# A change to a kernel

A Trainium2 kernel in raw Bass. Each change is traced through the code before it is run; then its result is given, and at the end why.

## The inputs

From the reference program:

~~~python
kernel_name = 'mk_dlrm_tower_d1_rec_r8_c3a659'
~~~

The reference program's inputs, by name, type and shape:

~~~text
dense_ctx: float32 [2048, 16]
ids: int32 [2048, 39]
tbl_0: float32 [1000, 16]
tbl_1: float32 [1250, 16]
tbl_2: float32 [12500, 16]
tbl_3: float32 [12500, 16]
tbl_4: float32 [125000, 16]
tbl_5: float32 [125000, 16]
tbl_6: float32 [1000, 16]
tbl_7: float32 [1000, 16]
tbl_8: float32 [1000, 16]
tbl_9: float32 [125000, 16]
tbl_10: float32 [125000, 16]
tbl_11: float32 [1250, 16]
tbl_12: float32 [1000, 16]
tbl_13: float32 [12500, 16]
tbl_14: float32 [1250, 16]
tbl_15: float32 [1250, 16]
tbl_16: float32 [12500, 16]
tbl_17: float32 [1000, 16]
tbl_18: float32 [1250, 16]
tbl_19: float32 [125000, 16]
tbl_20: float32 [1250, 16]
tbl_21: float32 [1000, 16]
tbl_22: float32 [125000, 16]
tbl_23: float32 [1000, 16]
tbl_24: float32 [125000, 16]
tbl_25: float32 [1000, 16]
tbl_26: float32 [1250, 16]
tbl_27: float32 [1000, 16]
tbl_28: float32 [1250, 16]
tbl_29: float32 [1250, 16]
tbl_30: float32 [1000, 16]
tbl_31: float32 [12500, 16]
tbl_32: float32 [125000, 16]
tbl_33: float32 [1250, 16]
tbl_34: float32 [125000, 16]
tbl_35: float32 [1250, 16]
tbl_36: float32 [1250, 16]
tbl_37: float32 [1000, 16]
tbl_38: float32 [1250, 16]
W_top1: float32 [272, 512]
b_top1: float32 [512]
W_top2: float32 [512, 256]
b_top2: float32 [256]
W_top3: float32 [256, 1]
L0_rec_W0: float32 [1521, 128]
L0_rec_W1: float32 [4992, 128]
~~~

## The kernel

This version passes the check below.

~~~python
import numpy as np
import concourse.bass as bass
from concourse import mybir
from contextlib import ExitStack
F32, F32R, BF16, I32 = mybir.dt.float32, mybir.dt.float32r, mybir.dt.bfloat16, mybir.dt.int32
ACT, ALU = mybir.ActivationFunctionType, mybir.AluOpType
BATCH, FIELDS, DIM = 2048, 39, 16
OUT = 128
DENSE, HID1, HID2 = 16, 512, 256
P = 128
TILE = 128
SUPER = 256
CHUNK = 32
COLS = CHUNK * DIM
N_SUPER = BATCH // SUPER
CHUNKS = SUPER // CHUNK
TILE_CHUNKS = TILE // CHUNK
PARTS = 3
ROWS = PARTS * FIELDS
ROTATIONS = ((0, 1, 6, 31, 0), (0, 2, 12, 23, 13), (0, 3, 7, 22))
SLOTS = 5
SLOT_DMAS = [16 * sum(u < len(r) for r in ROTATIONS) for u in range(SLOTS)]
SLOT_PAIRS = ((0, 1), (0, 2), (1, 2), (0, 3), (1, 3), (2, 3), (0, 4))
GROUPS = len(SLOT_PAIRS)
LAST_ROWS = 2 * FIELDS
SUBS = COLS // P
SUB_SAMPLES = P // DIM
MOMENTS = FIELDS + 1
TURN = DIM // 2
Z_BUFS = 4
HIGH_AHEAD = 2
MOMENTS_AT = 3
CIN2_STEP = -(-FIELDS // (GROUPS * (TILE_CHUNKS - 1)))
GATHERED = FIELDS * 16
def split_chunk(k, start):
    return k % TILE_CHUNKS == (2 if start and k < TILE_CHUNKS else 1)
def shared_uses(k, start, last):
    at = k % TILE_CHUNKS
    if start and k < TILE_CHUNKS:
        uses = {2: [(0, "base"), (2, "diag")], 3: [(0, "turn0"), (2, "turn1"), (4, "base"), (5, "diag")]}.get(at)
    else:
        uses = {2: [(0, "base"), (2, "diag"), (4, "turn0"), (6, "turn1")], 3: [(1, "base"), (3, "diag")]}.get(at)
    uses = uses or [(0, "base"), (2, "diag")]
    if last and k == CHUNKS - 1:
        uses = [u for u in uses if u[1] != "base"]
    if last and k >= TILE_CHUNKS:
        uses = [u for u in uses if "turn" not in u[1]]
    return uses
def group_rows(g):
    return ROWS if g < GROUPS - 1 else LAST_ROWS
def tower(nc, dense_t, ids, tables, pair_w, w1, w_top1a, w_top1b, b_top1, w_top2, b_top2, w_top3,
          select_const, ident_const, mask_const, out):
    ctx = ExitStack()
    with ctx:
        def sb(name, shape, dt=F32):
            return ctx.enter_context(nc.sbuf_tensor(name, shape, dt))
        def sem(name):
            return ctx.enter_context(nc.semaphore(name))
        pair_raw = sb("pair_raw", [ROWS, GROUPS, 2, OUT])
        w0_sb = sb("w0_sb", [ROWS, GROUPS, OUT])
        w0_high = sb("w0_high", [ROWS, GROUPS, OUT], F32R)
        w0_low = sb("w0_low", [ROWS, GROUPS, OUT], F32R)
        w1_sb = sb("w1_sb", [OUT, FIELDS, OUT])
        top1a_sb = sb("top1a_sb", [P, 2, HID1])
        top1b_sb = sb("top1b_sb", [DENSE, HID1])
        top2_sb = sb("top2_sb", [P, HID1 // P, HID2])
        top3_sb = sb("top3_sb", [P, HID2 // P])
        bias1_sb = sb("bias1_sb", [P, HID1 // P])
        bias2_sb = sb("bias2_sb", [P, HID2 // P])
        dense_sb = sb("dense_sb", [DENSE, BATCH])
        select_raw = sb("select_raw", [ROWS, ROWS])
        select_sb = sb("select_sb", [ROWS, ROWS], BF16)
        ident_raw = sb("ident_raw", [P, P])
        ident_sb = sb("ident_sb", [P, P], BF16)
        ident_f32 = ident_raw
        mask_sb = sb("mask_sb", [P, SUB_SAMPLES])
        ids_sb = sb("ids_sb", [P, 2 * N_SUPER + 2, FIELDS], I32)
        idx_sb = sb("idx_sb", [P, 2, 2, FIELDS], I32)
        emb = sb("emb", [P, 2, 2, FIELDS * DIM])
        rest = sb("rest", [P, FIELDS * DIM])
        parts = sb("parts", [P, PARTS, FIELDS * DIM], BF16)
        cols = sb("cols", [ROWS, 2, TILE * DIM], BF16)
        slots = sb("slots", [ROWS, 2, SLOTS, COLS])
        pairs = sb("pairs", [ROWS, Z_BUFS, COLS])
        pairs_high = sb("pairs_high", [ROWS, Z_BUFS, COLS], F32R)
        pairs_low = sb("pairs_low", [ROWS, Z_BUFS, COLS], F32R)
        x1_turned = sb("x1_turned", [OUT, COLS])
        x1_sb = sb("x1_sb", [P, 2, SUBS * OUT])
        diag = sb("diag", [P, 2, SUBS, SUB_SAMPLES, MOMENTS])
        moments = sb("moments", [OUT, 2, MOMENTS, TILE])
        res_sb = sb("res_sb", [P, 2, SUPER])
        hid1_sb = sb("hid1_sb", [P, HID1 // P, SUPER])
        hid2_sb = sb("hid2_sb", [P, HID2 // P, SUPER])
        y_sb = sb("y_sb", [1, SUPER])
        waited = sb("waited", [1, 2])
        cin1_ps = [ctx.enter_context(nc.psum_tensor(f"cin1_ps{i}", [OUT, COLS], F32)) for i in range(2)]
        x1_ps = ctx.enter_context(nc.psum_tensor("x1_ps", [P, SUBS * OUT], F32))
        cin2_ps = ctx.enter_context(nc.psum_tensor("cin2_ps", [OUT, TILE], F32))
        mom_ps = [ctx.enter_context(nc.psum_tensor(f"mom_ps{i}", [P, 512], F32)) for i in range(2)]
        misc_ps = ctx.enter_context(nc.psum_tensor("misc_ps", [P, 512], F32))
        top_ps = ctx.enter_context(nc.psum_tensor("top_ps", [P, 2, SUPER], F32))
        turn_ps = misc_ps[:, :].bitcast(BF16).rearrange("p (d b) -> p d b", b=TILE)
        MOM = SUB_SAMPLES * MOMENTS
        ids_loaded, idx_ready = sem("ids_loaded"), sem("idx_ready")
        gathered = [sem(f"gathered{t}") for t in range(2)]
        sel_loaded, pair_loaded, w1_loaded, top_loaded = (
            sem("sel_loaded"), sem("pair_loaded"), sem("w1_loaded"), sem("top_loaded"))
        waited_ready = sem("waited_ready")
        const_ready, ones_ready, w0_ready = sem("const_ready"), sem("ones_ready"), sem("w0_ready")
        high_done, rest_done, middle_done, split_done = (
            sem("high_done"), sem("rest_done"), sem("middle_done"), sem("split_done"))
        turned, cols_done = sem("turned"), sem("cols_done")
        base_sel, base_done = sem("base_sel"), sem("base_done")
        slot_loaded = [[sem(f"slot_loaded{b}_{u}") for u in range(SLOTS)] for b in range(2)]
        pairs_done, pairs_used = sem("pairs_done"), sem("pairs_used")
        pairs_rounded, pairs_split = sem("pairs_rounded"), sem("pairs_split")
        cin1_done, x1_turn, x1_done = sem("cin1_done"), sem("x1_turn"), sem("x1_done")
        diag_sel, diag_done = sem("diag_sel"), sem("diag_done")
        mom_sum, mom_done = sem("mom_sum"), sem("mom_done")
        cin2_sum, res_done = sem("cin2_sum"), sem("res_done")
        hid1_sum, hid1_done = sem("hid1_sum"), sem("hid1_done")
        hid2_sum, hid2_done = sem("hid2_sum"), sem("hid2_done")
        y_sum, y_done, y_stored = sem("y_sum"), sem("y_done"), sem("y_stored")
        def at_least(eng, semaphore, value):
            if not isinstance(value, int) or value > 0:
                eng.wait_ge(semaphore, value)
        def over_superblocks(eng, one):
            one(0)
            with eng.Fori(1, N_SUPER - 1) as sb_i:
                one(sb_i)
            one(N_SUPER - 1)
        def is_last(s):
            return isinstance(s, int) and s == N_SUPER - 1
        block = ctx.enter_context(nc.Block())
        @block.sync
        def _(sp):
            def rotate(c, k):
                sp.wait_ge(base_done, c + 1)
                b = k % 2
                for u in range(1, SLOTS):
                    for j in range(PARTS):
                        if u < len(ROTATIONS[j]):
                            r = ROTATIONS[j][u]
                            sp.dma_start(slots[j * FIELDS:(j + 1) * FIELDS, b, u, :],
                                         slots[r:r + FIELDS, b, 0, :]).then_inc(slot_loaded[b][u], 16)
            sp.dma_start(ids_sb[:, :, :], ids).then_inc(ids_loaded, 16)
            sp.dma_start(select_raw[:, :], select_const).then_inc(sel_loaded, 16)
            sp.dma_start(ident_raw[:, :], ident_const).then_inc(sel_loaded, 16)
            sp.dma_start(mask_sb[:, :], mask_const).then_inc(sel_loaded, 16)
            sp.dma_start(pair_raw[:, :, :, :], pair_w).then_inc(pair_loaded, 16)
            sp.dma_start(w1_sb[:, :, :], w1).then_inc(w1_loaded, 16)
            for dst, src in ((top1a_sb, w_top1a), (top1b_sb, w_top1b), (top2_sb, w_top2),
                             (top3_sb, w_top3), (bias1_sb, b_top1), (bias2_sb, b_top2),
                             (dense_sb, dense_t)):
                sp.dma_start(dst.ap(), src).then_inc(top_loaded, 16)
            def store_y(s):
                at_least(sp, y_done, s + 1)
                sp.dma_start(out[bass.ds(s * SUPER, SUPER), :].rearrange("b o -> o b"),
                             y_sb[:, :]).then_inc(y_stored, 16)
            rotate(0, 0)
            def superblock(s):
                start = isinstance(s, int) and s == 0
                for k in range(CHUNKS):
                    if not (is_last(s) and k == CHUNKS - 1):
                        rotate(CHUNKS * s + k + 1, (k + 1) % CHUNKS)
                    if k == CHUNKS - 1 and not start:
                        store_y(s - 1)
            over_superblocks(sp, superblock)
            store_y(N_SUPER - 1)
            sp.wait_ge(y_stored, 16 * N_SUPER)
        @block.gpsimd
        def _(pool):
            nc.gpsimd.memset(diag[:, 0], 0.0).then_inc(ones_ready, 1)
            nc.gpsimd.memset(diag[:, 1], 0.0).then_inc(ones_ready, 1)
            def superblock(s, b):
                for t in range(2):
                    for f in range(FIELDS):
                        pool.indirect_dma_start(
                            out=emb[:, b, t, f * DIM:(f + 1) * DIM], out_offset=None, in_=tables[f],
                            in_offset=bass.IndirectOffsetOnAxis(ap=idx_sb[:, b, t, f:f + 1], axis=0),
                        ).then_inc(gathered[t], 16)
            def before_next(s):
                for t in range(2):
                    pool.wait_ge(gathered[t], GATHERED * (s + 1))
                pool.wait_ge(idx_ready, s + 2)
                at_least(pool, rest_done, 2 * s)
                pool.wait_ge(waited_ready, s + 1)
                nc.gpsimd.tensor_tensor(waited[:, 1:2], waited[:, 0:1], waited[:, 0:1], ALU.add).then_inc(waited_ready, 1)
            nc.gpsimd.memset(waited[:, :], 0.0).then_inc(waited_ready, 1)
            pool.wait_ge(waited_ready, 1)
            pool.wait_ge(idx_ready, 1)
            superblock(0, 0)
            before_next(0)
            with pool.Fori(0, N_SUPER // 2 - 1) as pair:
                superblock(2 * pair + 1, 1)
                before_next(2 * pair + 1)
                superblock(2 * pair + 2, 0)
                before_next(2 * pair + 2)
            superblock(N_SUPER - 1, 1)
        @block.scalar
        def _(act):
            act.wait_ge(sel_loaded, 48)
            nc.scalar.copy(select_sb[:, :], select_raw[:, :]).then_inc(const_ready, 1)
            nc.scalar.copy(ident_sb[:, :], ident_raw[:, :]).then_inc(const_ready, 1)
            def high_part(s, t):
                act.wait_ge(gathered[t], GATHERED * (s + 1))
                at_least(act, turned, 2 * (2 * s + t))
                nc.scalar.copy(parts[:, 0, :], emb[:, s % 2, t, :]).then_inc(high_done, 1)
            def middle_part(s, t):
                act.wait_ge(rest_done, 2 * s + t + 1)
                nc.scalar.copy(parts[:, 1, :], rest[:, :]).then_inc(middle_done, 1)
            def store_cols(s, t, half):
                act.wait_ge(turned, 2 * (2 * s + t) + half + 1)
                dst = cols[:, t, :].rearrange("p (b d) -> p b d", d=DIM)[:, :, half * TURN:(half + 1) * TURN]
                nc.scalar.copy(dst, turn_ps[:ROWS].rearrange("p d b -> p b d")).then_inc(cols_done, 1)
            def store_base(c, k):
                act.wait_ge(base_sel, c + 1)
                at_least(act, pairs_done, GROUPS * (c - 1))
                nc.scalar.copy(slots[:, k % 2, 0, :], misc_ps[:ROWS, :]).then_inc(base_done, 1)
            def round_pairs(c, k, g):
                n, r, b = GROUPS * c + g, group_rows(g), (GROUPS * k + g) % Z_BUFS
                act.wait_ge(pairs_done, n + 1)
                at_least(act, pairs_used, n + 1 - Z_BUFS)
                nc.scalar.copy(pairs_high[:r, b, :], pairs[:r, b, :]).then_inc(pairs_rounded, 1)
            def store_cin1(c, k):
                act.wait_ge(pairs_used, GROUPS * (c + 1))
                at_least(act, x1_turn, c)
                nc.scalar.copy(x1_turned[:, :], cin1_ps[k % 2][:, :]).then_inc(cin1_done, 1)
            def store_x1(c, k):
                act.wait_ge(x1_turn, c + 1)
                at_least(act, mom_sum, SUBS * (c - 1))
                nc.scalar.copy(x1_sb[:, k % 2, :], x1_ps[:, :]).then_inc(x1_done, 1)
            def store_moments(c, k, j):
                act.wait_ge(mom_sum, SUBS * c + j + 1)
                first = (k % TILE_CHUNKS * SUBS + j) * SUB_SAMPLES
                nc.scalar.copy(moments[:, k // TILE_CHUNKS, :, first:first + SUB_SAMPLES],
                               mom_ps[j % 2][:, :MOM].rearrange("p (b m) -> p m b", m=MOMENTS)).then_inc(mom_done, 1)
            def store_results(s, t):
                act.wait_ge(cin2_sum, 2 * s + t + 1)
                at_t = slice(t * TILE, (t + 1) * TILE)
                nc.scalar.copy(res_sb[:, 0, at_t], moments[:, t, FIELDS, :]).then_inc(res_done, 1)
                nc.scalar.copy(res_sb[:, 1, at_t], cin2_ps[:, :]).then_inc(res_done, 1)
            def hidden1(s, half):
                act.wait_ge(hid1_sum, 2 * s + half + 1)
                for j in range(2):
                    o = 2 * half + j
                    nc.scalar.activation(hid1_sb[:, o, :], top_ps[:, j, :], ACT.Relu,
                                         bias=bias1_sb[:, o:o + 1]).then_inc(hid1_done, 1)
            def hidden2(s):
                act.wait_ge(hid2_sum, s + 1)
                for j in range(HID2 // P):
                    nc.scalar.activation(hid2_sb[:, j, :], top_ps[:, j, :], ACT.Relu,
                                         bias=bias2_sb[:, j:j + 1]).then_inc(hid2_done, 1)
            def store_result(s):
                act.wait_ge(y_sum, s + 1)
                at_least(act, y_stored, 16 * s)
                nc.scalar.copy(y_sb[:, :], top_ps[0:1, 0, :]).then_inc(y_done, 1)
            TOP_STEPS = [lambda s: hidden1(s, 0), lambda s: hidden1(s, 1), hidden2, store_result]
            def superblock(s):
                first = isinstance(s, int) and s == 0
                for k in range(CHUNKS):
                    c = CHUNKS * s + k
                    before = not (first and k == 0)
                    split = split_chunk(k, first) and not (is_last(s) and k >= TILE_CHUNKS)
                    t = (k // TILE_CHUNKS + 1) % 2
                    s_t = s if t else s + 1
                    uses = dict(shared_uses(k, first, is_last(s)))
                    k1 = (k - 1) % CHUNKS
                    if before:
                        store_cin1(c - 1, k1)
                    for g in range(GROUPS):
                        ka, ga = divmod(GROUPS * k + g + HIGH_AHEAD, GROUPS)
                        if not (is_last(s) and ka == CHUNKS):
                            round_pairs(CHUNKS * s + ka, ka, ga)
                        if g == 1 and before:
                            store_x1(c - 1, k1)
                        use = uses.get(g)
                        if use == "base":
                            store_base(c + 1, k + 1)
                        elif use in ("turn0", "turn1"):
                            store_cols(s_t, t, int(use[-1]))
                        if g >= MOMENTS_AT and before:
                            store_moments(c - 1, k1, g - MOMENTS_AT)
                        if split and g == 2:
                            high_part(s_t, t)
                        if split and g == 4:
                            middle_part(s_t, t)
                    if k == TILE_CHUNKS - 1 and not first:
                        store_results(s - 1, 1)
                    if k == 2 * TILE_CHUNKS - 1:
                        store_results(s, 0)
                    if not first and k >= TILE_CHUNKS:
                        TOP_STEPS[k - TILE_CHUNKS](s - 1)
            high_part(0, 0)
            middle_part(0, 0)
            store_cols(0, 0, 0)
            store_cols(0, 0, 1)
            store_base(0, 0)
            act.wait_ge(w0_ready, 1)
            nc.scalar.copy(w0_high[:, :, :], w0_sb[:, :, :]).then_inc(w0_ready, 1)
            for g in range(HIGH_AHEAD):
                round_pairs(0, 0, g)
            act.wait_ge(top_loaded, 7 * 16)
            over_superblocks(act, superblock)
            c = N_SUPER * CHUNKS - 1
            store_cin1(c, CHUNKS - 1)
            store_x1(c, CHUNKS - 1)
            for j in range(SUBS):
                store_moments(c, CHUNKS - 1, j)
            store_results(N_SUPER - 1, 1)
            for step in TOP_STEPS:
                step(N_SUPER - 1)
        @block.vector
        def _(dve):
            def rest_part(s, t):
                dve.wait_ge(high_done, 2 * s + t + 1)
                nc.vector.tensor_tensor(rest[:, :], emb[:, s % 2, t, :], parts[:, 0, :], ALU.subtract).then_inc(rest_done, 1)
            def low_part(s, t):
                dve.wait_ge(middle_done, 2 * s + t + 1)
                nc.vector.tensor_tensor(parts[:, 2, :], rest[:, :], parts[:, 1, :], ALU.subtract).then_inc(split_done, 1)
            def multiply(s, k, g):
                c = CHUNKS * s + k
                n, nk = GROUPS * c + g, GROUPS * k + g
                a, b = SLOT_PAIRS[g]
                if g == 0:
                    dve.wait_ge(base_done, c + 1)
                if a == 0:
                    dve.wait_ge(slot_loaded[k % 2][b], SLOT_DMAS[b] * (CHUNKS // 2 * s + k // 2 + 1))
                at_least(dve, pairs_split, n + 1 - Z_BUFS)
                r = group_rows(g)
                nc.vector.tensor_tensor(pairs[:r, nk % Z_BUFS, :], slots[:r, k % 2, a, :], slots[:r, k % 2, b, :],
                                        ALU.mult).then_inc(pairs_done, 1)
            def low_pairs(c, k, g):
                n, r, b = GROUPS * c + g, group_rows(g), (GROUPS * k + g) % Z_BUFS
                dve.wait_ge(pairs_rounded, n + 1)
                at_least(dve, pairs_used, n + 1 - Z_BUFS)
                nc.vector.tensor_tensor(pairs_low[:r, b, :], pairs[:r, b, :], pairs_high[:r, b, :].bitcast(F32),
                                        ALU.subtract).then_inc(pairs_split, 1)
            def fill_diagonal(c, k):
                dve.wait_ge(diag_sel, c + 1)
                at_least(dve, mom_sum, SUBS * (c - 1))
                fields = misc_ps[:, :SUBS * FIELDS].rearrange("p (j m) -> p j m", m=FIELDS)
                shape = [P, SUBS, SUB_SAMPLES, FIELDS]
                nc.vector.tensor_tensor(
                    diag[:, k % 2, :, :, 0:FIELDS], fields.unsqueeze(2).to_broadcast(shape),
                    mask_sb[:, :].unsqueeze(1).unsqueeze(3).to_broadcast(shape), ALU.mult,
                ).then_inc(diag_done, 1)
            def take_indices(s, b):
                nc.vector.tensor_copy(idx_sb[:, b], ids_sb[:, bass.ds(2 * s, 2), :]).then_inc(idx_ready, 1)
            dve.wait_ge(ids_loaded, 16)
            take_indices(0, 0)
            take_indices(1, 1)
            dve.wait_ge(ones_ready, 2)
            dve.wait_ge(sel_loaded, 48)
            for b in range(2):
                nc.vector.tensor_copy(diag[:, b, :, :, FIELDS],
                                      mask_sb[:, :].unsqueeze(1).to_broadcast([P, SUBS, SUB_SAMPLES])).then_inc(ones_ready, 1)
            rest_part(0, 0)
            low_part(0, 0)
            dve.wait_ge(pair_loaded, 16)
            nc.vector.tensor_tensor(w0_sb[:, :, :], pair_raw[:, :, 0, :], pair_raw[:, :, 1, :], ALU.add).then_inc(w0_ready, 1)
            dve.wait_ge(w0_ready, 2)
            nc.vector.tensor_tensor(w0_low[:, :, :], w0_sb[:, :, :], w0_high[:, :, :].bitcast(F32),
                                    ALU.subtract).then_inc(w0_ready, 1)
            def superblock(s):
                first = isinstance(s, int) and s == 0
                for k in range(CHUNKS):
                    split = split_chunk(k, first) and not (is_last(s) and k >= TILE_CHUNKS)
                    t = (k // TILE_CHUNKS + 1) % 2
                    s_t = s if t else s + 1
                    c = CHUNKS * s + k
                    for g in range(GROUPS):
                        multiply(s, k, g)
                        if g:
                            low_pairs(c, k, g - 1)
                        elif not (first and k == 0):
                            low_pairs(c - 1, (k - 1) % CHUNKS, GROUPS - 1)
                        if split and g == 5:
                            rest_part(s_t, t)
                    fill_diagonal(c, k)
                    if split:
                        low_part(s_t, t)
                    if k == 3 and not is_last(s):
                        for tile in range(2):
                            dve.wait_ge(gathered[tile], GATHERED * (s + 1))
                        take_indices(s + 2, s % 2)
            over_superblocks(dve, superblock)
            low_pairs(N_SUPER * CHUNKS - 1, CHUNKS - 1, GROUPS - 1)
        @block.tensor
        def _(pe):
            mm = nc.tensor.matmul
            def turn(s, t, half):
                pe.wait_ge(split_done, 2 * s + t + 1)
                by_dim = parts[:, :, :].rearrange("p a (m d) -> p d (a m)", d=DIM)
                for i in range(TURN):
                    last = nc.tensor.transpose(turn_ps[:ROWS, i, :], by_dim[:, half * TURN + i, :], ident_sb[:, :])
                last.then_inc(turned, 1)
            def column_range(k):
                first = k % TILE_CHUNKS * COLS
                return cols[:, k // TILE_CHUNKS % 2, first:first + COLS]
            def select_base(c, k):
                mm(misc_ps[:ROWS, :], select_sb[:, :], column_range(k),
                   start=True, stop=True).then_inc(base_sel, 1)
            def select_diagonal(k):
                for j in range(SUBS):
                    last = mm(misc_ps[:, j * FIELDS:(j + 1) * FIELDS], column_range(k)[:, j * P:(j + 1) * P],
                              select_sb[:, 0:FIELDS], start=True, stop=True)
                last.then_inc(diag_sel, 1)
            def cin1(c, k, g):
                r, b = group_rows(g), (GROUPS * k + g) % Z_BUFS
                pe.wait_ge(pairs_split, GROUPS * c + g + 1)
                if g == 0:
                    at_least(pe, cin1_done, c - 1)
                for weights, products in ((w0_high, pairs_high), (w0_low, pairs_high), (w0_high, pairs_low)):
                    last = mm(cin1_ps[k % 2][:, :], weights[:r, g, :], products[:r, b, :],
                              start=(g == 0 and weights is w0_high and products is pairs_high),
                              stop=(g == GROUPS - 1 and products is pairs_low))
                last.then_inc(pairs_used, 1)
            def turn_x1(c):
                pe.wait_ge(cin1_done, c + 1)
                at_least(pe, x1_done, c)
                for j in range(SUBS):
                    last = nc.tensor.transpose(x1_ps[:, j * OUT:(j + 1) * OUT], x1_turned[:, j * P:(j + 1) * P],
                                               ident_f32[:, :])
                last.then_inc(x1_turn, 1)
            def sum_moments(c, k, j):
                if j == 0:
                    pe.wait_ge(x1_done, c + 1)
                    pe.wait_ge(diag_done, c + 1)
                at_least(pe, mom_done, SUBS * c + j - 1)
                mm(mom_ps[j % 2][:, :MOM], x1_sb[:, k % 2, j * OUT:(j + 1) * OUT], diag[:, k % 2, j, :, :],
                   start=True, stop=True).then_inc(mom_sum, 1)
            def cin2(s, t, fields):
                for m in fields:
                    if m == 0:
                        pe.wait_ge(mom_done, SUBS * TILE_CHUNKS * (2 * s + t + 1))
                        at_least(pe, res_done, 2 * (2 * s + t))
                    last = mm(cin2_ps[:, :], w1_sb[:, m, :], moments[:, t, m, :], start=(m == 0), stop=(m == FIELDS - 1))
                    if m == FIELDS - 1:
                        last.then_inc(cin2_sum, 1)
            def hidden1(s, half):
                if half:
                    pe.wait_ge(hid1_done, 4 * s + 2)
                else:
                    pe.wait_ge(res_done, 4 * (s + 1))
                    at_least(pe, y_done, s)
                for j in range(2):
                    o = (2 * half + j) * P
                    for i in range(2):
                        mm(top_ps[:, j, :], top1a_sb[:, i, o:o + P], res_sb[:, i, :], start=(i == 0), stop=False)
                    last = mm(top_ps[:, j, :], top1b_sb[:, o:o + P], dense_sb[:, bass.ds(s * SUPER, SUPER)],
                              start=False, stop=True)
                last.then_inc(hid1_sum, 1)
            def hidden2(s):
                pe.wait_ge(hid1_done, 4 * (s + 1))
                for j in range(HID2 // P):
                    for i in range(HID1 // P):
                        last = mm(top_ps[:, j, :], top2_sb[:, i, j * P:(j + 1) * P], hid1_sb[:, i, :],
                                  start=(i == 0), stop=(i == HID1 // P - 1))
                last.then_inc(hid2_sum, 1)
            def result(s):
                pe.wait_ge(hid2_done, 2 * (s + 1))
                for i in range(HID2 // P):
                    last = mm(top_ps[0:1, 0, :], top3_sb[:, i:i + 1], hid2_sb[:, i, :],
                              start=(i == 0), stop=(i == HID2 // P - 1))
                last.then_inc(y_sum, 1)
            TOP_STEPS = [lambda s: hidden1(s, 0), lambda s: hidden1(s, 1), hidden2, result]
            pe.wait_ge(const_ready, 2)
            turn(0, 0, 0)
            pe.wait_ge(cols_done, 1)
            turn(0, 0, 1)
            pe.wait_ge(cols_done, 2)
            select_base(0, 0)
            pe.wait_ge(w0_ready, 3)
            pe.wait_ge(ones_ready, 4)
            pe.wait_ge(w1_loaded, 16)
            pe.wait_ge(top_loaded, 7 * 16)
            def shared_use(s, k, use):
                first, last = isinstance(s, int) and s == 0, is_last(s)
                uses = [u for _, u in shared_uses(k, first, last)]
                c, t = CHUNKS * s + k, (k // TILE_CHUNKS + 1) % 2
                s_t = s if t else s + 1
                if use != uses[0]:
                    prior, kp = uses[uses.index(use) - 1], k
                elif first and k == 0:
                    prior, kp = "base", -1
                else:
                    prior, kp = shared_uses((k - 1) % CHUNKS, first, last and k > 0)[-1][1], k - 1
                if prior == "base":
                    pe.wait_ge(base_done, c - k + kp + 2)
                elif prior == "diag":
                    pe.wait_ge(diag_done, c - k + kp + 1)
                else:
                    tiles = 2 * s + k // TILE_CHUNKS + (1 if kp // TILE_CHUNKS == k // TILE_CHUNKS else 0)
                    pe.wait_ge(cols_done, 2 * tiles + int(prior[-1]) + 1)
                if use == "base":
                    if (k + 1) % TILE_CHUNKS == 0:
                        pe.wait_ge(cols_done, 2 * (2 * s + (k + 1) // TILE_CHUNKS + 1))
                    select_base(c + 1, (k + 1) % CHUNKS)
                elif use == "diag":
                    select_diagonal(k)
                else:
                    turn(s_t, t, int(use[-1]))
            def superblock(s):
                first = isinstance(s, int) and s == 0
                for k in range(CHUNKS):
                    c = CHUNKS * s + k
                    before = not (first and k == 0)
                    uses = dict(shared_uses(k, first, is_last(s)))
                    for g in range(GROUPS):
                        if g in uses:
                            shared_use(s, k, uses[g])
                        cin1(c, k, g)
                        if g == 1 and before:
                            turn_x1(c - 1)
                        if g >= MOMENTS_AT and before:
                            sum_moments(c - 1, (k - 1) % CHUNKS, g - MOMENTS_AT)
                        slot = (k % TILE_CHUNKS - 1) * GROUPS + g
                        if slot >= 0 and not (first and k < TILE_CHUNKS):
                            fields = range(slot * CIN2_STEP, min(FIELDS, (slot + 1) * CIN2_STEP))
                            if k < TILE_CHUNKS:
                                cin2(s - 1, 1, fields)
                            else:
                                cin2(s, 0, fields)
                    if not first and k >= TILE_CHUNKS:
                        TOP_STEPS[k - TILE_CHUNKS](s - 1)
            over_superblocks(pe, superblock)
            c = N_SUPER * CHUNKS - 1
            turn_x1(c)
            for j in range(SUBS):
                sum_moments(c, CHUNKS - 1, j)
            cin2(N_SUPER - 1, 1, range(FIELDS))
            for step in TOP_STEPS:
                step(N_SUPER - 1)
def select_constant():
    rows = np.arange(ROWS) % FIELDS
    return (rows[:, None] == rows[None, :]).astype(np.float32)
def pair_rows():
    j, m = np.divmod(np.arange(ROWS), FIELDS)
    turn = np.array([[r[u] if u < len(r) else -1 for u in range(SLOTS)] for r in ROTATIONS])
    a, b = np.array(SLOT_PAIRS).T
    x, y = ((m[:, None] + turn[j][:, i]) % FIELDS for i in (a, b))
    return x * FIELDS + y, y * FIELDS + x, x == y, (turn[j][:, a] < 0) | (turn[j][:, b] < 0)
def kernel(**inputs):
    import concourse.bacc as bacc
    from concourse.bass_utils import run_bass_kernel_spmd
    a = {k: np.ascontiguousarray(v) for k, v in inputs.items()}
    w0, rows = a["L0_rec_W0"], pair_rows()
    pair_w = np.stack([w0[rows[0]], w0[rows[1]]], axis=2)
    pair_w[rows[2], 1] = 0
    pair_w[rows[3]] = 0
    arrays = {
        "dense_t": a["dense_ctx"].T,
        "ids": np.pad(a["ids"], ((0, SUPER), (0, 0))).reshape(-1, TILE, FIELDS).transpose(1, 0, 2),
        **{f"tbl_{f}": a[f"tbl_{f}"] for f in range(FIELDS)},
        "pair_w": pair_w,
        "w1": a["L0_rec_W1"].reshape(FIELDS, OUT, OUT).transpose(1, 0, 2),
        "w_top1a": a["W_top1"][:2 * P].reshape(2, P, HID1).transpose(1, 0, 2),
        "w_top1b": a["W_top1"][2 * P:],
        "b_top1": a["b_top1"].reshape(HID1 // P, P).T,
        "w_top2": a["W_top2"].reshape(HID1 // P, P, HID2).transpose(1, 0, 2),
        "b_top2": a["b_top2"].reshape(HID2 // P, P).T,
        "w_top3": a["W_top3"][:, 0].reshape(HID2 // P, P).T,
        "select_const": select_constant(),
        "ident_const": np.eye(P, dtype=np.float32),
        "mask_const": (np.arange(P)[:, None] // DIM == np.arange(SUB_SAMPLES)).astype(np.float32),
    }
    arrays = {f"in_{k}": np.ascontiguousarray(v) for k, v in arrays.items()}
    nc = bacc.Bacc("TRN2", target_bir_lowering=False, num_devices=1)
    ap = {k[3:]: nc.dram_tensor(k, v.shape, mybir.dt.from_np(v.dtype), kind="ExternalInput").ap()
          for k, v in arrays.items()}
    out = nc.dram_tensor("out_y", (BATCH, 1), F32, kind="ExternalOutput").ap()
    tower(nc, ap["dense_t"], ap["ids"], [ap[f"tbl_{f}"] for f in range(FIELDS)], ap["pair_w"], ap["w1"],
          ap["w_top1a"], ap["w_top1b"], ap["b_top1"], ap["w_top2"], ap["b_top2"], ap["w_top3"],
          ap["select_const"], ap["ident_const"], ap["mask_const"], out)
    r = run_bass_kernel_spmd(nc, [arrays], core_ids=[0])
    return r.results[0]["out_y"]
~~~

## The check

Each version is built for the chip and then run in the instruction-level simulator with its race detector on. The run must end, and the outputs must be finite and agree with the reference within bounds. A version can fail by a data race, a semaphore race, a deadlock, NaN or inf, wrong values, a read of memory that it has not written, or a refusal by the build. The simulator fills memory that was never written with NaN and refuses most reads of bytes that still belong to an earlier tile. The race detector takes semaphore waits and drains, with what follows from them, as order. Queue order serves between TensorE's matmuls and transposes, except in the row-tile case below; on another engine it does not order a compute instruction's write after an earlier compute instruction's read, whatever the distance. It also counts as data races, when nothing orders them, two engines on one PSUM bank and 32-partition quadrant, reads included; two matmuls from different row tiles of one tiling mode into one bank and quadrant; and two Pool instructions in which different Q7 cores both read or both write the same 16 partitions, the cores being counted from each operand's start partition. A wait on an engine's compute instruction covers its earlier compute instructions. Most reads of SBUF or PSUM bytes last written under another tensor's name are refused, padding included.

## Change 1, to the kernel above

~~~diff
--- before.py
+++ after.py
@@ -27,9 +27,12 @@
 SUB_SAMPLES = P // DIM
 MOMENTS = FIELDS + 1
 TURN = DIM // 2
-Z_BUFS = 4
-HIGH_AHEAD = 2
+PAIR_BUFS = 4
+Z_BUFS = 7
+HIGH_AHEAD = 4
+LOW_LAG = 2
 MOMENTS_AT = 3
+TURN_X1_AT = 2
 CIN2_STEP = -(-FIELDS // (GROUPS * (TILE_CHUNKS - 1)))
 GATHERED = FIELDS * 16
 def split_chunk(k, start):
@@ -37,7 +40,7 @@
 def shared_uses(k, start, last):
     at = k % TILE_CHUNKS
     if start and k < TILE_CHUNKS:
-        uses = {2: [(0, "base"), (2, "diag")], 3: [(0, "turn0"), (2, "turn1"), (4, "base"), (5, "diag")]}.get(at)
+        uses = {2: [(0, "base"), (2, "diag")], 3: [(0, "turn0"), (1, "turn1"), (2, "base"), (4, "diag")]}.get(at)
     else:
         uses = {2: [(0, "base"), (2, "diag"), (4, "turn0"), (6, "turn1")], 3: [(1, "base"), (3, "diag")]}.get(at)
     uses = uses or [(0, "base"), (2, "diag")]
@@ -56,8 +59,6 @@
             return ctx.enter_context(nc.sbuf_tensor(name, shape, dt))
         def sem(name):
             return ctx.enter_context(nc.semaphore(name))
-        pair_raw = sb("pair_raw", [ROWS, GROUPS, 2, OUT])
-        w0_sb = sb("w0_sb", [ROWS, GROUPS, OUT])
         w0_high = sb("w0_high", [ROWS, GROUPS, OUT], F32R)
         w0_low = sb("w0_low", [ROWS, GROUPS, OUT], F32R)
         w1_sb = sb("w1_sb", [OUT, FIELDS, OUT])
@@ -81,7 +82,7 @@
         parts = sb("parts", [P, PARTS, FIELDS * DIM], BF16)
         cols = sb("cols", [ROWS, 2, TILE * DIM], BF16)
         slots = sb("slots", [ROWS, 2, SLOTS, COLS])
-        pairs = sb("pairs", [ROWS, Z_BUFS, COLS])
+        pairs = sb("pairs", [ROWS, PAIR_BUFS, COLS])
         pairs_high = sb("pairs_high", [ROWS, Z_BUFS, COLS], F32R)
         pairs_low = sb("pairs_low", [ROWS, Z_BUFS, COLS], F32R)
         x1_turned = sb("x1_turned", [OUT, COLS])
@@ -93,6 +94,9 @@
         hid2_sb = sb("hid2_sb", [P, HID2 // P, SUPER])
         y_sb = sb("y_sb", [1, SUPER])
         waited = sb("waited", [1, 2])
+        scratch = moments[:ROWS, 0].rearrange("p m b -> p (m b)")
+        pair_raw = scratch[:, :GROUPS * 2 * OUT].rearrange("p (g x o) -> p g x o", g=GROUPS, x=2)
+        w0_sb = scratch[:, GROUPS * 2 * OUT:GROUPS * 3 * OUT].rearrange("p (g o) -> p g o", g=GROUPS)
         cin1_ps = [ctx.enter_context(nc.psum_tensor(f"cin1_ps{i}", [OUT, COLS], F32)) for i in range(2)]
         x1_ps = ctx.enter_context(nc.psum_tensor("x1_ps", [P, SUBS * OUT], F32))
         cin2_ps = ctx.enter_context(nc.psum_tensor("cin2_ps", [OUT, TILE], F32))
@@ -218,10 +222,10 @@
                 at_least(act, pairs_done, GROUPS * (c - 1))
                 nc.scalar.copy(slots[:, k % 2, 0, :], misc_ps[:ROWS, :]).then_inc(base_done, 1)
             def round_pairs(c, k, g):
-                n, r, b = GROUPS * c + g, group_rows(g), (GROUPS * k + g) % Z_BUFS
+                n, r, b, bp = GROUPS * c + g, group_rows(g), (GROUPS * k + g) % Z_BUFS, (GROUPS * k + g) % PAIR_BUFS
                 act.wait_ge(pairs_done, n + 1)
                 at_least(act, pairs_used, n + 1 - Z_BUFS)
-                nc.scalar.copy(pairs_high[:r, b, :], pairs[:r, b, :]).then_inc(pairs_rounded, 1)
+                nc.scalar.copy(pairs_high[:r, b, :], pairs[:r, bp, :]).then_inc(pairs_rounded, 1)
             def store_cin1(c, k):
                 act.wait_ge(pairs_used, GROUPS * (c + 1))
                 at_least(act, x1_turn, c)
@@ -266,13 +270,13 @@
                     s_t = s if t else s + 1
                     uses = dict(shared_uses(k, first, is_last(s)))
                     k1 = (k - 1) % CHUNKS
-                    if before:
-                        store_cin1(c - 1, k1)
                     for g in range(GROUPS):
                         ka, ga = divmod(GROUPS * k + g + HIGH_AHEAD, GROUPS)
                         if not (is_last(s) and ka == CHUNKS):
                             round_pairs(CHUNKS * s + ka, ka, ga)
-                        if g == 1 and before:
+                        if g == 0 and before:
+                            store_cin1(c - 1, k1)
+                        if g == TURN_X1_AT and before:
                             store_x1(c - 1, k1)
                         use = uses.get(g)
                         if use == "base":
@@ -326,15 +330,15 @@
                     dve.wait_ge(base_done, c + 1)
                 if a == 0:
                     dve.wait_ge(slot_loaded[k % 2][b], SLOT_DMAS[b] * (CHUNKS // 2 * s + k // 2 + 1))
-                at_least(dve, pairs_split, n + 1 - Z_BUFS)
+                at_least(dve, pairs_split, n + 1 - PAIR_BUFS)
                 r = group_rows(g)
-                nc.vector.tensor_tensor(pairs[:r, nk % Z_BUFS, :], slots[:r, k % 2, a, :], slots[:r, k % 2, b, :],
+                nc.vector.tensor_tensor(pairs[:r, nk % PAIR_BUFS, :], slots[:r, k % 2, a, :], slots[:r, k % 2, b, :],
                                         ALU.mult).then_inc(pairs_done, 1)
             def low_pairs(c, k, g):
-                n, r, b = GROUPS * c + g, group_rows(g), (GROUPS * k + g) % Z_BUFS
+                n, r, b, bp = GROUPS * c + g, group_rows(g), (GROUPS * k + g) % Z_BUFS, (GROUPS * k + g) % PAIR_BUFS
                 dve.wait_ge(pairs_rounded, n + 1)
                 at_least(dve, pairs_used, n + 1 - Z_BUFS)
-                nc.vector.tensor_tensor(pairs_low[:r, b, :], pairs[:r, b, :], pairs_high[:r, b, :].bitcast(F32),
+                nc.vector.tensor_tensor(pairs_low[:r, b, :], pairs[:r, bp, :], pairs_high[:r, b, :].bitcast(F32),
                                         ALU.subtract).then_inc(pairs_split, 1)
             def fill_diagonal(c, k):
                 dve.wait_ge(diag_sel, c + 1)
@@ -371,10 +375,10 @@
                     c = CHUNKS * s + k
                     for g in range(GROUPS):
                         multiply(s, k, g)
-                        if g:
-                            low_pairs(c, k, g - 1)
+                        if g >= LOW_LAG:
+                            low_pairs(c, k, g - LOW_LAG)
                         elif not (first and k == 0):
-                            low_pairs(c - 1, (k - 1) % CHUNKS, GROUPS - 1)
+                            low_pairs(c - 1, (k - 1) % CHUNKS, GROUPS + g - LOW_LAG)
                         if split and g == 5:
                             rest_part(s_t, t)
                     fill_diagonal(c, k)
@@ -385,7 +389,8 @@
                             dve.wait_ge(gathered[tile], GATHERED * (s + 1))
                         take_indices(s + 2, s % 2)
             over_superblocks(dve, superblock)
-            low_pairs(N_SUPER * CHUNKS - 1, CHUNKS - 1, GROUPS - 1)
+            for g in range(GROUPS - LOW_LAG, GROUPS):
+                low_pairs(N_SUPER * CHUNKS - 1, CHUNKS - 1, g)
         @block.tensor
         def _(pe):
             mm = nc.tensor.matmul
@@ -511,7 +516,7 @@
                         if g in uses:
                             shared_use(s, k, uses[g])
                         cin1(c, k, g)
-                        if g == 1 and before:
+                        if g == TURN_X1_AT and before:
                             turn_x1(c - 1)
                         if g >= MOMENTS_AT and before:
                             sum_moments(c - 1, (k - 1) % CHUNKS, g - MOMENTS_AT)
~~~

### Trace

1. The hunks in order.
- Constants: `PAIR_BUFS = 4`, `Z_BUFS` 4→7, `HIGH_AHEAD` 2→4, new `LOW_LAG = 2`, new `TURN_X1_AT = 2`.
- `shared_uses`, first tile, k=3: turn1 at g=1, base at g=2, diag at g=4.
- `pair_raw` and `w0_sb` stop being tensors and become views of `moments[:ROWS, 0]`.
- `pairs` takes `PAIR_BUFS` slots; `pairs_high` and `pairs_low` take 7.
- `round_pairs` and `low_pairs` read `pairs` at `bp`.
- ScalarE superblock: `store_cin1` moves after the round at g=0, and `store_x1` moves to g=2.
- `multiply` waits `pairs_split` at n+1-4.
- VectorE: `low_pairs` lags by two, with a tail of two calls.
- TensorE: `turn_x1` moves to g=2.

2. Scratch views. `moments[:, 0]` holds 40*128 = 5120 fp32 per partition. The views end at 7*3*128 = 2688, so they fit, and the partitions 0..116 exist. The DMA writes `pair_raw` and VectorE waits `pair_loaded` 16 before the add. The add writes `w0_sb` (w0_ready 1), the ScalarE copy makes 2, and `w0_low` makes 3. Could the first `store_moments` overwrite `w0_sb` too early? It waits `mom_sum` 1, which TensorE raises only after `pe.wait_ge(w0_ready, 3)`, so every scratch read is over. The tensor name is `moments` on both sides, and `cin2` reads only what `store_moments` rewrote. This is ordered.

3. Space. Per partition, the removed tensors free 7168+3584 = 10752 bytes, and six more 2048-byte slots add 12288. Net growth is 1536 bytes. The sum of all tensors is 198862 bytes, about 194 KiB, under the roughly 208 KiB usable that the Trainium skill gives on its SBUF page.

4. Slot arithmetic. The period is 56 products a superblock, and 56%4 = 0 and 56%7 = 0, so indices computed from k agree across superblocks. For product n, `multiply` writes `pairs[n%4]` after `pairs_split` n-3, meaning low n-4 is complete. That low waited `pairs_rounded` n-3, so ScalarE's read of the slot is also past. `round_pairs` n and `low_pairs` n overwrite slot n%7 after `pairs_used` n-6, meaning `cin1` of n-7 is complete. That `cin1` waited the split of n-7, so VectorE's read of `pairs_high` is covered too. No race appears here.

5. Lag on VectorE. At g=0 and 1 of a later chunk the calls are `low_pairs(c-1, ..., 5)` and `(…, 6)`; from g=2 they are 0..4. The tail handles 5 and 6 of the last chunk. Every product is split once and in order. Before `multiply` n, lows up to n-3 have been issued, and it needs n-4, so this wait alone cannot block itself.

6. Rounding ahead. The prologue rounds products 0..3. At (k, g) ScalarE rounds n+4. At g=3, `divmod(7*k + 3 + 4, 7)` gives (k+1, 0), so the round belongs to the next chunk. It waits `pairs_done` ≥ 7(c+1)+1, which is `multiply(k+1, 0)`. In the earlier kernel this crossing came at g=5. What must VectorE finish before that multiply, and does any of it depend on ScalarE work issued after g=3?

7. Base dependency. `multiply(k+1, 0)` needs `base_done` c+2. ScalarE runs `store_base(c+1)` at g=0, at g=1 (k%4=3), or at g=2 in the first tile's k=3. All precede g=3, so this is satisfied; the edit of `shared_uses` moved that base for it.

8. Diagonal dependency. VectorE also runs `fill_diagonal(c)`, waiting `diag_sel` c+1. TensorE selects the diagonal at g=2, 3 or, at the latest, 4 in k=3 of the first tile. Before g=4 it needs `cin1` g=3, whose product ScalarE rounded in the preceding chunk, and `sum_moments` j=0, which needs `store_x1` at g=2. Both are issued before ScalarE's g=3 round. This one closes.

9. Split dependency. In a split chunk, VectorE's program after the g loop is `fill_diagonal(c, k)`, then `if split: low_part(s_t, t)`, and only then the next chunk's `multiply`. `low_part` begins with `dve.wait_ge(middle_done, 2 * s + t + 1)`. ScalarE raises that in `if split and g == 4: middle_part(s_t, t)`, a line the diff leaves at g=4. Does the g=3 round precede it? It does: the round opens the body of g=3.

10. First occurrence, with numbers. `split_chunk(2, True)` is true (2%4 = 2); k=0 and 1 of the first superblock do not split. At s=0, k=2: t = 1, s_t = 0. The prologue has left `middle_done` at 1.
- ScalarE at g=2 runs round 20 - 2 = product 14+2+4 = 20, (2,6), and then `high_part(0, 1)`. At g=3 it reaches round of product 21 and executes `act.wait_ge(pairs_done, 22)`.
- VectorE runs multiplies 14..20 and `rest_part(0, 1)` at g=5 (high_done 2 is met), then `fill_diagonal`, then `low_part(0, 1)`, which waits `middle_done` ≥ 2.
- Product 21 is `multiply(0, 3, 0)`, behind that wait, so `pairs_done` stays at 21.
- `middle_part(0, 1)` is behind ScalarE's wait, so `middle_done` stays at 1.

11. Correction of a slip in step 10: the g=2 product is simply 14+2+4 = 20; the "20 - 2" there means nothing. The cycle does not depend on it.

12. Can another path break the cycle? `middle_done` is raised only by `middle_part`, and `pairs_done` only by `multiply`. Each engine's instruction stream blocks on its own wait, so neither reaches the other's increment. With the earlier lead of two, the crossing round came at g=5, after `middle_part` at g=4, which is why the cycle was absent.

13. Remaining moves. `store_cin1` after the g=0 round: that round needs `pairs_used` only through product n-3, in the preceding chunk, and TensorE's `cin1` g=0 and 1 need nothing from `store_cin1(c-1)` since the two PSUM tensors alternate. `turn_x1` and `store_x1` at g=2 match each other, before `sum_moments` at g=3.

14. Weighing. Buffers, aliasing and space hold. The ScalarE–VectorE cycle at the first superblock's third chunk is certain on every schedule, and nothing faulty was found before it. The forecast is a deadlock in the first superblock.

Verdict before the run: it deadlocks (chance of passing: 3 in 100).

### Result

The version deadlocked.

~~~text
DeadlockException: Deadlock detected!
simulate(): machine quiescent with 6 timeline(s) still parked — deadlock:
  Core 0: ACT waits for DVE, DVE waits for ACT.
  The program has branches, so an instruction said to be still to come may never run.
  Core 0: ACT is stuck at I-1471 (EventSemaphore, just before kernel.py:228): pairs_done (Sem130) is 20 and must be >= 21. DVE I-2910 (TensorTensor, kernel.py:335) would add 1, but comes 2 instructions after I-2907, where DVE is stuck; 147 more instructions would add to it.
  Core 0: DVE is stuck at I-2907 (TensorTensor, kernel.py:321): high_done (Sem112) is 1 and must be >= 2. ACT I-1477 (TensorCopy, kernel.py:212) would add 1, but comes 4 instructions after I-1471, where ACT is stuck; 4 more instructions would add to it.
  Core 0: SP is stuck at I-114 (DMACopy, kernel.py:148): base_done (Sem119) is 4 and must be >= 5. ACT I-1521 (TensorCopy, kernel.py:223) would add 1, but comes 31 instructions after I-1471, where ACT is stuck; 19 more instructions would add to it.
  Core 0: PE is stuck at I-4336 (EventSemaphore, just before kernel.py:436): x1_done (Sem136) is 1 and must be >= 2. ACT I-1474 (TensorCopy, kernel.py:236) would add 1, but comes 2 instructions after I-1471, where ACT is stuck; 22 more instructions would add to it.
  Core 0: PL is stuck at I-6189 (FusedRegOps, just before kernel.py:192): idx_ready (Sem101) is 2 and must be >= 3. DVE I-2964 (TensorCopy, kernel.py:353) would add 1, but comes 36 instructions after I-2907, where DVE is stuck; 1 more instruction would add to it.
~~~

## Trying a fix

The cycle closes one handshake earlier than step 10 has it. ACT is stuck at `pairs_done` 20, needing 21: the round of product 20, (2,6), which opens g=2. DVE is stuck at `high_done` 1, needing 2: `rest_part(0, 1)`, issued at g=5 before `multiply(0, 2, 6)`. `high_part(0, 1)` follows ACT's blocked round, so step 10's "high_done 2 is met" is false. `HIGH_AHEAD = 4` set this off: with 2, product (2,6) was rounded at g=4, after `high_part`. SP, PE and PL wait on these two engines. A repair must issue `high_part` before the g=2 round, and `middle_part` before the g=3 round of (3,0), which step 9's cycle would otherwise block next. Moving both on ScalarE keeps the lead of four.

~~~diff
--- before.py
+++ after.py
@@ -286,7 +286,7 @@
                         if g >= MOMENTS_AT and before:
                             store_moments(c - 1, k1, g - MOMENTS_AT)
+                        if split and g == 1:
+                            high_part(s_t, t)
                         if split and g == 2:
-                            high_part(s_t, t)
-                        if split and g == 4:
                             middle_part(s_t, t)
                     if k == TILE_CHUNKS - 1 and not first:
~~~

With `high_part` at the end of g=1, `rest_part` can run before product (k,6) is needed. With `middle_part` at the end of g=2, `low_part` can finish before (k+1,0) is needed. Their own waits rest on earlier work: `turned` belongs to a previous tile, and `rest_part` needs rounds only through (k,3). Buffer reuse and counts are unchanged. The remaining risk is another fault beyond the third chunk, hidden so far; the other paths traced close. Chance of passing: 90 in 100.

The patched version passed the check.

The pass confirms that the two moved lines on ScalarE clear the stop and that no second fault shows; it was not run on a chip. The order is cured with the lead and lag kept. Neither move was tested alone. "A repair must issue `high_part` before the g=2 round, and `middle_part` before the g=3 round" is too strong: issuing `rest_part` and `low_part` later on VectorE could also break the cycles.

## Why change 1 failed

The rule comes from the code: an engine's instruction stream stops at an unmet wait, so nothing queued behind it can help to meet it. With a lead of 2, the g=2 round needed only product (2,4), issued before `rest_part` at g=5; that protected the same lines. A chip would hang too, since the waits and increments are in the program itself.

The trace in hindsight. The trace reached the deadlock by a wrong cause: its cycle through `middle_done` lies later than the one that stopped the run. Step 6 chose the g=3 round and left the g=2 one untested.

Step 10 is false in "(high_done 2 is met)". "VectorE runs multiplies 14..20" should be 14..19; "`pairs_done` stays at 21" should be 20; ScalarE stops in the round of product 20, so it does not go on to "then `high_part(0, 1)`" and never reaches the wait for 22. VectorE likewise never reaches that chunk's `fill_diagonal` and `low_part`.

Step 14 calls the cycle through `middle_done` "certain on every schedule", but this version stops before it can form. Step 14's "nothing faulty was found before it" missed that earlier cycle.

The cycle of steps 9 and 10 does follow from the code once `high_part` is released (not run). The patched version lacks it. Its build bears out step 3's conclusion that the tensors fit.

To carry over. When a change increases how far one engine runs ahead of another, recompute for every g which product each early wait needs, and check that no work queued behind that wait is needed by the other engine before it makes that product. Test each handshake in the chunk, here `high_done` as well as `middle_done`.
